# A change to a kernel

A Trainium2 kernel in raw Bass. Each change is traced through the code before it is run; then its result is given, and at the end why.

## The inputs

From the reference program:

~~~python
kernel_name = 'mk_prb_d1_jaxref_r4_e9b5a7'
_drawn_inputs = setup_inputs
def setup_inputs(seed: int=0):
    np.random.seed(seed)
    _w = jnp.asarray
    def _L0_attn_setup():
        import jax, jax.numpy as jnp
        import numpy as np
        D_MODEL = 256
        N_HEAD = 16
        SEQ = 512
        BATCH = 2
        key = jax.random.key(seed)
        x = jax.random.normal(key, (BATCH, SEQ, D_MODEL), dtype=jnp.float32)
        return {'x': x}
    _L0_attn_in = _L0_attn_setup()
    def _L0_ffn_setup():
        import jax, jax.numpy as jnp
        import numpy as np
        LORA_DIM = 16
        LORA_TOKEN_INDEX = 1
        B, S, D, H = (4, 512, 256, 1024)
        key = jax.random.key(seed)
        ks = jax.random.split(key, 6)
        x = jax.random.normal(ks[0], (B, S, D), dtype=jnp.float32)
        W1 = jax.random.normal(ks[1], (H, D), dtype=jnp.float32) * 0.02
        b1 = jnp.zeros((H,), dtype=jnp.float32)
        W2 = jax.random.normal(ks[2], (D, H), dtype=jnp.float32) * 0.02
        b2 = jnp.zeros((D,), dtype=jnp.float32)
        scale = jnp.asarray(0.001, dtype=jnp.float32)
        return {'x': x, 'W1': W1, 'b1': b1, 'W2': W2, 'b2': b2, 'scale': scale}
    _L0_ffn_in = _L0_ffn_setup()
    _d = {'L0_attn_x': _L0_attn_in['x'], 'L0_ffn_W1': _L0_ffn_in['W1'], 'L0_ffn_b1': _L0_ffn_in['b1'], 'L0_ffn_W2': _L0_ffn_in['W2'], 'L0_ffn_b2': _L0_ffn_in['b2'], 'L0_ffn_scale': _L0_ffn_in['scale']}
    _x0 = _d['L0_attn_x']
    _d['L0_attn_x'] = jax.random.normal(jax.random.fold_in(jax.random.key(seed), 1), (8, 1024, 256), dtype=_x0.dtype)
    del _x0
    return _d
def setup_inputs(seed=0):
    import zlib
    import numpy as np
    out = dict(_drawn_inputs(seed))
    spreads = {'L0_ffn_b1': (0.0, 0.313), 'L0_ffn_b2': (0.0, 0.1)}
    factors = {}
    for name, (base, spread) in spreads.items():
        noise = np.random.default_rng([zlib.crc32(name.encode()), seed]).standard_normal(out[name].shape)
        drawn = base * np.exp(spread * noise) if base else spread * noise
        out[name] = jnp.asarray(drawn.astype(out[name].dtype))
    for name, factor in factors.items():
        out[name] = (out[name] * factor).astype(out[name].dtype)
    return out
~~~

## The kernel

This version passes the check below.

~~~python
from contextlib import ExitStack
import concourse.bass as bass
from concourse import mybir
FP32 = mybir.dt.float32
FP32R = mybir.dt.float32r
FP16 = mybir.dt.float16
I32 = mybir.dt.int32
ALU = mybir.AluOpType
ACT = mybir.ActivationFunctionType
B, S, D, HID = 8, 1024, 256, 1024
P = 128
HEADS, HD = 16, 16
NT = S // P
DT = D // P
MT = HID // P
BANK = 512
GH = 4
GROUPS = HEADS // GH
VW = 32
QSCALE = 1024.0
EXP_SCALE = HD ** -0.5 / QSCALE ** 2
EPS = 1e-5
CHUNK = 512
NLORA = 4
SLOTS = [
    [(0, 0, 512)],
    [(1, 128, 384), (3, 384, 128)],
    [(0, 512, 512)],
    [(2, 256, 256), (6, 768, 256)],
    [(1, 512, 512)],
    [(4, 512, 512)],
    [(2, 512, 512)],
    [(5, 640, 384), (7, 896, 128)],
    [(3, 512, 512)],
]
NS = len(SLOTS)
HALF0_DONE = 4
SLOTS_SEQ = NS * GROUPS
LEAD = 2
RING = 3
assert all(sum(n for _, _, n in segs) == BANK for segs in SLOTS)
assert sum(n for segs in SLOTS for _, _, n in segs) == sum(S - P * kb for kb in range(NT))
def columns(slot):
    at = 0
    for kb, q0, n in SLOTS[slot]:
        yield kb, q0, n, at, q0 == kb * P
        at += n
DIAG = [any(c[4] for c in columns(i)) for i in range(NS)]
DIAG_BEFORE = [sum(DIAG[:i]) for i in range(NS + 1)]
DIAG_GROUP = DIAG_BEFORE[NS]
def masks_until(slot):
    return slot // NS * DIAG_GROUP + DIAG_BEFORE[slot % NS]
TILES_0, TILES = 2 * LEAD, 2 * SLOTS_SEQ
MASKS_0, MASKS = masks_until(LEAD), DIAG_GROUP * GROUPS
FFN_CHUNKS = S // CHUNK
XT_USES = 4
TB = CHUNK // P
USES_0 = XT_USES
USES = FFN_CHUNKS * (MT + TB) + 2 * GROUPS + XT_USES
GELUS = FFN_CHUNKS * MT
STACK_DMAS = 1 + GH
STORE_DMAS = 3
HEAD_ROWS = 4 * HD
CONST_DMAS = 3
CHAIN = 53
CHAIN_0 = 20
def attention_ffn(nc, x, w1t, w2t, b1, b2, scale, out):
    ctx = ExitStack()
    with ctx:
        def sb(name, shape, dt=FP32):
            return ctx.enter_context(nc.sbuf_tensor(name, shape, dt))
        def pb(name, shape):
            return ctx.enter_context(nc.psum_tensor(name, shape, FP32))
        def sem(name):
            return ctx.enter_context(nc.semaphore(name))
        k_dram = nc.dram_tensor("k_dram", [B, HEADS, HD, 2, S], FP16, kind="Internal").ap()
        q_dram = nc.dram_tensor("q_dram", [B, HEADS, HD, 2, 2, S], FP16, kind="Internal").ap()
        even_dram = nc.dram_tensor("even_dram", [B, 2 * NLORA, D], FP32, kind="Internal").ap()
        q_stack = sb("q_stack", [P, 2, 2, S], FP16)
        k_stack = sb("k_stack", [P, 2, GH, S], FP16)
        probs = sb("probs", [P, RING, GH, BANK])
        v_ones = sb("v_ones", [P, NT, HEADS, VW])
        xn = sb("xn", [P, NT, D])
        xt_w2 = sb("xt_w2", [P, DT * S])
        xt = xt_w2[:, :].rearrange("p (t s) -> p t s", t=DT)
        w2 = xt_w2[:, :].rearrange("p (t o) -> p t o", t=MT)
        w1 = sb("w1", [P, DT, HID])
        xt_hi = sb("xt_hi", [P, DT, S], FP32R)
        xt_lo = sb("xt_lo", [P, DT, S], FP32R)
        xt_pair = sb("xt_pair", [P, 2, DT, S], FP16)
        w1_hi = sb("w1_hi", [P, DT, HID], FP32R)
        w1_lo = sb("w1_lo", [P, DT, HID], FP32R)
        w2_hi = sb("w2_hi", [P, MT, D], FP32R)
        w2_lo = sb("w2_lo", [P, MT, D], FP32R)
        gelu = sb("gelu", [P, 2, CHUNK])
        g_hi = sb("g_hi", [P, MT, CHUNK], FP32R)
        g_lo = sb("g_lo", [P, MT, CHUNK], FP32R)
        even = sb("even", [P, 2 * NLORA, D])
        odd = sb("odd", [P, DT, 2 * NLORA])
        acc = sb("acc", [P, NT, D])
        o_sb = sb("o_sb", [P, 2, BANK])
        rden = sb("rden", [P, TB, GH, 1])
        o_norm = sb("o_norm", [P, TB, GH * HD])
        stats = sb("stats", [P, NT, 6])
        mean_var = sb("mean_var", [P, NT, 2])
        var_eps = sb("var_eps", [P, NT, 1])
        rstd = sb("rstd", [P, NT, 1])
        newton = sb("newton", [P, NT, 1])
        ident = sb("ident", [P, P])
        b1_sb = sb("b1_sb", [P, MT])
        b2_sb = sb("b2_sb", [P, D])
        scale_sb = sb("scale_sb", [P, 1])
        scores = pb("scores", [P, 2, 2 * BANK])
        o_ps = pb("o_ps", [P, 2, BANK])
        work = pb("work", [P, 2, BANK])
        consts_in = sem("consts_in")
        b1_in = sem("b1_in")
        ident_zero, ident_made = sem("ident_zero"), sem("ident_made")
        stack_zeroed, v_ones_made = sem("stack_zeroed"), sem("v_ones_made")
        x_in = [sem("x_in0"), sem("x_in1")]
        acc_in, w1_in, w2_in = sem("acc_in"), sem("w1_in"), sem("w2_in")
        stacks_in = [sem("stacks_in0"), sem("stacks_in1")]
        even_out, even_in, out_stored = sem("even_out"), sem("even_in"), sem("out_stored")
        pair_out = [sem(f"pair_out{t}") for t in range(DT)]
        scores_ready, exp_done, masked, pv_done = sem("scores_ready"), sem("exp_done"), sem("masked"), sem("pv_done")
        o_evac = [sem("o_evac0"), sem("o_evac1")]
        work_ready = sem("work_ready")
        work_free = [sem("work_free0"), sem("work_free1")]
        g_split = sem("g_split")
        w1_ready, w2_ready = sem("w1_ready"), sem("w2_ready")
        xn_ready, pair_ready, xt_split, v_ready = sem("xn_ready"), sem("pair_ready"), sem("xt_split"), sem("v_ready")
        acc_done = sem("acc_done")
        chain = sem("chain")
        block = ctx.enter_context(nc.Block())
        def over_sequences(eng, sequence):
            with eng.Fori(0, B - 1) as b:
                sequence(b, False)
            sequence(B - 1, True)
        def worked_out(eng, value):
            return value if isinstance(value, int) else eng.to_reg(value)
        @block.sync
        def _(sp):
            def load_x(b):
                for half in range(2):
                    blocks = slice(NT // 2 * half, NT // 2 * (half + 1))
                    sp.dma_start(xn[:, blocks, :], x[b, :, :].rearrange("(t p) d -> p t d", p=P)[:, blocks, :])\
                      .then_inc(x_in[half], 16)
            def load_acc(b, half):
                blocks = slice(TB * half, TB * (half + 1))
                sp.dma_start(acc[:, blocks, :], x[b, :, :].rearrange("(t p) d -> p t d", p=P)[:, blocks, :])\
                  .then_inc(acc_in, 16)
            def store_acc(b, half):
                blocks = slice(TB * half, TB * (half + 1))
                sp.wait_ge(acc_done, 2 * b + half + 1)
                sp.dma_start(out[b, :, :].rearrange("(t p) d -> p t d", p=P)[:, blocks, :], acc[:, blocks, :])\
                  .then_inc(out_stored, 16)
            def load_w1():
                sp.dma_start(w1[:, :, :], w1t.rearrange("(t p) h -> p t h", p=P)).then_inc(w1_in, 16)
            def load_w2():
                sp.dma_start(w2, w2t.rearrange("(t p) o -> p t o", p=P)).then_inc(w2_in, 16)
            def exchange_even(b):
                sp.dma_start(even_dram[b, :, :], xn[1:1 + 4 * NLORA:2, 0, :]).then_inc(even_out, 16)
                sp.wait_ge(even_out, 16 * b + 16)
                sp.dma_start(even[:, :, :], even_dram[b, :, :].partition_broadcast(P)).then_inc(even_in, 16)
            def store_pair(b, t):
                heads = slice(HEADS // DT * t, HEADS // DT * (t + 1))
                sp.dma_start(k_dram[b, heads, :, :, :].rearrange("h c a s -> (h c) a s"),
                             xt_pair[:, :, t, :]).then_inc(pair_out[t], 16)
                for half in range(2):
                    sp.dma_start(q_dram[b, heads, :, :, half, :].rearrange("h c a s -> (h c) a s"),
                                 xt_pair[:, half, t, :].unsqueeze(1).broadcast_to([P, 2, S])).then_inc(pair_out[t], 16)
            def load_stacks(b, g):
                sp.dma_start(q_stack[:, g % 2, :, :],
                             q_dram[b, GH * g:GH * (g + 1), :, :, :, :].rearrange("(u h) c a e s -> (h c a e) u s", h=2))\
                  .then_inc(stacks_in[g % 2], 16)
                for j in range(GH):
                    sp.dma_start(k_stack[HEAD_ROWS * (j % 2):HEAD_ROWS * (j % 2 + 1), g % 2, j, :],
                                 k_dram[b, GH * g + j, :, :, :].rearrange("c a s -> (c a) s").unsqueeze(1)
                                 .broadcast_to([2 * HD, 2, S])).then_inc(stacks_in[g % 2], 16)
            load_x(0)
            sp.dma_start(scale_sb[:, :], scale.partition_broadcast(P)).then_inc(consts_in, 16)
            sp.dma_start(b2_sb[:, :], b2.partition_broadcast(P)).then_inc(consts_in, 16)
            sp.dma_start(b1_sb[:, :], b1).then_inc(b1_in, 16)
            load_w1()
            sp.wait_ge(xn_ready, 1)
            exchange_even(0)
            sp.wait_ge(pair_ready, 1)
            store_pair(0, 0)
            sp.wait_ge(pair_out[0], 16 * STORE_DMAS)
            sp.wait_ge(stack_zeroed, 1)
            load_stacks(0, 0)
            load_stacks(0, 1)
            for t in range(1, DT):
                sp.wait_ge(pair_ready, t + 1)
                store_pair(0, t)
            sp.wait_ge(xt_split, 1)
            load_w2()
            for half in range(2):
                load_acc(0, half)
            for t in range(1, DT):
                sp.wait_ge(pair_out[t], 16 * STORE_DMAS)
            def sequence(b, last):
                if not last:
                    sp.wait_ge(v_ready, GROUPS * b + GROUPS)
                    load_x(b + 1)
                sp.wait_ge(scores_ready, TILES * b + 2 * NS)
                load_stacks(b, 2)
                if not last:
                    used, normed = worked_out(sp, b + 1), worked_out(sp, b + 2)
                    sp.wait_ge(w2_ready, used)
                    sp.wait_ge(xn_ready, normed)
                    exchange_even(b + 1)
                    load_w1()
                sp.wait_ge(scores_ready, TILES * b + 4 * NS)
                load_stacks(b, 3)
                if not last:
                    stored, scored = worked_out(sp, 16 * STORE_DMAS * b + 32 * STORE_DMAS), worked_out(sp, TILES * b + 6 * NS)
                    for t in range(DT):
                        sp.wait_ge(pair_ready, DT * b + DT + t + 1)
                        store_pair(b + 1, t)
                    for t in range(DT):
                        sp.wait_ge(pair_out[t], stored)
                    sp.wait_ge(scores_ready, scored)
                    load_stacks(b + 1, 0)
                    sp.wait_ge(xt_split, b + 2)
                    load_w2()
                    sp.wait_ge(scores_ready, TILES * b + TILES + 1)
                    load_stacks(b + 1, 1)
                for half in range(2):
                    store_acc(b, half)
                    if not last:
                        sp.wait_ge(out_stored, 32 * b + 16 * half + 16)
                        load_acc(b + 1, half)
            over_sequences(sp, sequence)
            sp.wait_ge(out_stored, 32 * B)
        @block.gpsimd
        def _(pool):
            pool.memset(k_stack[:, :, :, :].rearrange("p a h s -> p (a h s)").bitcast(FP32), 0.0).then_inc(stack_zeroed, 1)
            pool.memset(ident[:, :], 0.0).then_inc(ident_zero, 1)
            pool.memset(v_ones[:, :, :, HD:HD + 1], 1.0)
            pool.memset(v_ones[:, :, :, HD + 1:VW], 0.0).then_inc(v_ones_made, 1)
            pool.wait_ge(ident_zero, 1)
            pool.affine_select(out=ident[:, :], in_=ident[:, :], compare_op=ALU.not_equal, fill=1.0, base=0,
                               pattern=[[-1, P]], channel_multiplier=1).then_inc(ident_made, 1)
            def mask(b, slot):
                i = slot % NS
                if not DIAG[i]:
                    return
                exps = worked_out(pool, TILES * b + 2 * slot + 2)
                pool.wait_ge(ident_made, 1)
                pool.wait_ge(exp_done, exps)
                for _, _, _, at, diagonal in columns(i):
                    if diagonal:
                        blk = probs[:, slot % RING, :, at:at + P]
                        last = pool.affine_select(out=blk, in_=blk, compare_op=ALU.is_ge, fill=0.0, base=0,
                                                  pattern=[[0, GH], [1, P]], channel_multiplier=-1)
                last.then_inc(masked, 1)
            for slot in range(LEAD):
                mask(0, slot)
            def sequence(b, last):
                for slot in range(LEAD, SLOTS_SEQ if last else SLOTS_SEQ + LEAD):
                    mask(b, slot)
            over_sequences(pool, sequence)
        @block.scalar
        def _(act):
            def exps(b, slot):
                for half in range(2):
                    act.wait_ge(scores_ready, TILES * b + 2 * slot + half + 1)
                    act.activation(probs[:, slot % RING, 2 * half:2 * half + 2, :].rearrange("p h q -> p (h q)"),
                                   scores[:, half, :], ACT.Exp, scale=EXP_SCALE).then_inc(exp_done, 1)
            def gelus(b, c):
                for m in range(MT):
                    use = use_of(b, "ffn1", c, m)
                    act.wait_ge(work_ready, USES_0 + USES * b + use + 1)
                    if m >= 2:
                        act.wait_ge(g_split, GELUS * b + MT * c + m - 1)
                    act.activation(gelu[:, m % 2, :], work[:, use % 2, :], ACT.Gelu,
                                   bias=b1_sb[:, m:m + 1]).then_inc(work_free[use % 2], 1)
            for slot in range(LEAD):
                exps(0, slot)
            act.wait_ge(b1_in, 16)
            def sequence(b, last):
                for slot in range(SLOTS_SEQ):
                    if not last or slot + LEAD < SLOTS_SEQ:
                        exps(b, slot + LEAD)
                    if slot in FFN1_AFTER:
                        gelus(b, FFN1_AFTER.index(slot))
            over_sequences(act, sequence)
        @block.tensor
        def _(pe):
            def bank_for(b, use):
                pe.wait_ge(work_free[use % 2], (USES_0 + USES * b) // 2 + use // 2 if isinstance(b, int)
                           else b * (USES // 2) + USES_0 // 2 + use // 2)
                return use % 2
            def score_tile(b, slot, half):
                g, i = slot // NS % GROUPS, slot % NS
                if i == 0 and half == 0:
                    loads = 16 * STACK_DMAS * (slot // NS // 2 + 1)
                    pe.wait_ge(stacks_in[g % 2], 2 * 16 * STACK_DMAS * b + loads)
                for j in (2 * half, 2 * half + 1):
                    for kb, q0, n, at, _ in columns(i):
                        last = pe.matmul(scores[:, half, (j % 2) * BANK + at:(j % 2) * BANK + at + n],
                                         k_stack[:, g % 2, j, kb * P:(kb + 1) * P],
                                         q_stack[:, g % 2, j // 2, q0:q0 + n], start=at == 0, stop=True,
                                         skip_group_check=True)
                last.then_inc(scores_ready, 1)
            def times_v(b, slot):
                g, i = slot // NS, slot % NS
                if i == 0:
                    pe.wait_ge(v_ready, GROUPS * b + g + 1)
                pe.wait_ge(exp_done, TILES * b + 2 * slot + 2)
                if DIAG[i]:
                    pe.wait_ge(masked, MASKS * b + masks_until(slot + 1))
                for kb, q0, n, at, _ in columns(i):
                    half = q0 // BANK
                    if kb == 0 and g:
                        pe.wait_ge(o_evac[half], GROUPS * b + g)
                    for j in range(GH):
                        last = pe.matmul(o_ps[VW * j:VW * (j + 1), half, q0 % BANK:q0 % BANK + n],
                                         v_ones[:, kb, GH * g + j, :], probs[:, slot % RING, j, at:at + n],
                                         start=kb == 0, stop=True, skip_group_check=True)
                last.then_inc(pv_done, 1)
            def ffn1(b, c):
                tok = slice(CHUNK * c, CHUNK * (c + 1))
                if c == 0:
                    pe.wait_ge(w1_ready, b + 1)
                    pe.wait_ge(xt_split, b + 1)
                for m in range(MT):
                    hid = slice(P * m, P * (m + 1))
                    bank = bank_for(b, use_of(b, "ffn1", c, m))
                    passes = [(w, xx, t) for t in range(DT) for w, xx in ((w1_hi, xt_hi), (w1_hi, xt_lo), (w1_lo, xt_hi))]
                    for n, (w, xx, t) in enumerate(passes):
                        last = pe.matmul(work[:, bank, :], w[:, t, hid], xx[:, t, tok],
                                         start=n == 0, stop=n == len(passes) - 1)
                    last.then_inc(work_ready, 1)
            def ffn2(b, c, tb):
                if tb == 0:
                    pe.wait_ge(w2_ready, b + 1)
                    pe.wait_ge(g_split, GELUS * b + MT * (c + 1))
                tok = slice(P * tb, P * (tb + 1))
                bank = bank_for(b, use_of(b, "ffn2", c, tb))
                passes = [(gg, w, m) for m in range(MT) for gg, w in ((g_hi, w2_hi), (g_hi, w2_lo), (g_lo, w2_hi))]
                for n, (gg, w, m) in enumerate(passes):
                    last = pe.matmul(work[:, bank, 0:D], gg[:, m, tok], w[:, m, :],
                                     start=n == 0, stop=n == len(passes) - 1)
                last.then_inc(work_ready, 1)
            def transpose_o(b, g, half):
                pe.wait_ge(o_evac[half], GROUPS * b + g + 1)
                bank = bank_for(b, use_of(b, "o", g, half))
                for t in range(TB):
                    last = pe.transpose(work[:, bank, P * t:P * (t + 1)], o_sb[:, half, P * t:P * (t + 1)], ident[:, :])
                last.then_inc(work_ready, 1)
            def transpose_xn(b, u):
                if isinstance(b, int) and b < 0:
                    bank = u % 2
                    if u >= 2:
                        pe.wait_ge(work_free[bank], u // 2)
                    pe.wait_ge(xn_ready, 1)
                else:
                    bank = bank_for(b, use_of(b, "xn", u))
                    pe.wait_ge(xn_ready, b + 2)
                for t in range(BANK // P):
                    last = pe.transpose(work[:, bank, P * t:P * (t + 1)],
                                        xn[:, 4 * (u % 2) + t, P * (u // 2):P * (u // 2 + 1)], ident[:, :])
                last.then_inc(work_ready, 1)
            pe.wait_ge(ident_made, 1)
            for u in range(XT_USES):
                transpose_xn(-1, u)
            for slot in range(LEAD):
                for half in range(2):
                    if slot:
                        pe.wait_ge(exp_done, 2 * slot + half - 1)
                    score_tile(0, slot, half)
            def sequence(b, last):
                for slot in range(SLOTS_SEQ):
                    ahead = slot + LEAD if not last or slot + LEAD < SLOTS_SEQ else None
                    for half in range(2):
                        if ahead is not None:
                            pe.wait_ge(exp_done, TILES * b + 2 * ahead + half - 1)
                            score_tile(b, ahead, half)
                        if half == (slot in FFN1_AFTER):
                            times_v(b, slot)
                    for what, *arg in EXTRAS[slot]:
                        if what == "ffn1":
                            ffn1(b, *arg)
                        elif what == "ffn2":
                            ffn2(b, *arg)
                        elif what == "o":
                            transpose_o(b, *arg)
                        elif not last:
                            transpose_xn(b, *arg)
            over_sequences(pe, sequence)
        @block.vector
        def _(dve):
            steps = [0]
            def link(base, ins):
                steps[0] += 1
                ins.then_inc(chain, 1)
                dve.wait_ge(chain, base + steps[0])
            def ln_stats(base, b):
                for t in range(NT):
                    if t % (NT // 2) == 0:
                        dve.wait_ge(x_in[t // (NT // 2)], 16 * b + 16)
                    ins = dve.bn_stats(stats[:, t, :], xn[:, t, :])
                steps[0] += 1
                ins.then_inc(chain, 1)
                count = worked_out(dve, base + steps[0])
                dve.wait_ge(v_ones_made, 1)
                dve.wait_ge(chain, count)
                for t in range(NT):
                    ins = dve.bn_aggr(mean_var[:, t, :], stats[:, t, :])
                link(base, ins)
            def ln_rstd(base):
                link(base, dve.tensor_scalar(var_eps[:, :, :], mean_var[:, :, 1:2], EPS, None, ALU.add))
                link(base, dve.tensor_scalar(newton[:, :, :].bitcast(I32), var_eps[:, :, :].bitcast(I32), 1, None,
                                             ALU.logical_shift_right))
                link(base, dve.tensor_scalar(rstd[:, :, :].bitcast(I32), newton[:, :, :].bitcast(I32), -1.0,
                                             float(0x5F3759DF), ALU.mult, ALU.add))
                for _ in range(3):
                    link(base, dve.scalar_tensor_tensor(newton[:, :, :], rstd[:, :, :], -0.5, rstd[:, :, :], ALU.mult, ALU.mult))
                    link(base, dve.tensor_tensor(newton[:, :, :], newton[:, :, :], var_eps[:, :, :], ALU.mult))
                    link(base, dve.scalar_tensor_tensor(rstd[:, :, :], newton[:, :, :], 1.5, rstd[:, :, :], ALU.add, ALU.mult))
            def ln_apply():
                for t in range(NT):
                    ins = dve.tensor_scalar(xn[:, t, :], xn[:, t, :], mean_var[:, t, 0:1], rstd[:, t, :],
                                            ALU.subtract, ALU.mult)
                ins.then_inc(xn_ready, 1)
            def evac_xt(ready, u, bank):
                dve.wait_ge(work_ready, ready)
                dve.tensor_copy(xt[:, u // 2, BANK * (u % 2):BANK * (u % 2 + 1)], work[:, bank, :])\
                   .then_inc(work_free[bank], 1)
            def split_pair(base, b, t, free):
                dve.wait_ge(work_free[1], free)
                dve.wait_ge(work_free[0], free)
                if not (isinstance(b, int) and b == 0):
                    dve.wait_ge(pair_out[t], 16 * STORE_DMAS * b)
                link(base, dve.tensor_scalar(xt_pair[:, 0, t, :], xt[:, t, :], QSCALE, None, ALU.mult))
                dve.scalar_tensor_tensor(xt_pair[:, 1, t, :], xt[:, t, :], QSCALE, xt_pair[:, 0, t, :],
                                         ALU.mult, ALU.subtract).then_inc(pair_ready, 1)
            def split(base, hi, lo, full, done):
                link(base, dve.tensor_copy(hi, full))
                dve.tensor_tensor(lo, full, hi.bitcast(FP32), ALU.subtract).then_inc(done, 1)
            def scale_odd(base):
                rows = xt[:, :, 2:2 + 4 * NLORA:2]
                link(base, dve.tensor_scalar(odd[:, :, :], rows, scale_sb[:, 0:1], None, ALU.mult))
            def split_xt(base):
                split(base, xt_hi[:, :, :], xt_lo[:, :, :], xt, xt_split)
            def copy_v(g):
                dve.tensor_copy(v_ones[:, :, GH * g:GH * (g + 1), 0:HD],
                                xn[:, :, GH * HD * g:GH * HD * (g + 1)].rearrange("p t (h d) -> p t h d", h=GH))\
                   .then_inc(v_ready, 1)
            def add_m1(base, b):
                dve.wait_ge(w1_in, 16 * b + 16)
                dve.wait_ge(even_in, 16 * b + 16)
                for t in range(DT):
                    for i in range(NLORA):
                        part = w1[:, t, D * i:D * (i + 1)]
                        ins = dve.scalar_tensor_tensor(part, even[:, i, :], odd[:, t, i:i + 1], part, ALU.mult, ALU.add)
                link(base, ins)
                split(base, w1_hi[:, :, :], w1_lo[:, :, :], w1[:, :, :], w1_ready)
            def add_m2(base, b):
                dve.wait_ge(w2_in, 16 * b + 16)
                step = HID // D
                cols = D // NLORA
                w2_v = w2.rearrange("p (c t) o -> p c t o", t=DT)
                for t in range(DT):
                    for i in range(NLORA):
                        part = w2_v[:, :, t, cols * i:cols * (i + 1)]
                        ins = dve.scalar_tensor_tensor(
                            part, even[:, NLORA + i, :].rearrange("p (a c) -> p c a", c=step),
                            odd[:, t, NLORA + i:NLORA + i + 1], part, ALU.mult, ALU.add)
                link(base, ins)
                split(base, w2_hi[:, :, :], w2_lo[:, :, :], w2, w2_ready)
            def evac_o(b, g, half):
                slots = NS * g + (HALF0_DONE if half == 0 else NS)
                dve.wait_ge(pv_done, SLOTS_SEQ * b + slots)
                dve.tensor_copy(o_sb[:, half, :], o_ps[:, half, :]).then_inc(o_evac[half], 1)
            def add_o(base, b, g, half):
                use = use_of(b, "o", g, half)
                dve.wait_ge(work_ready, USES_0 + USES * b + use + 1)
                o_t = work[:, use % 2, :].rearrange("p (t h c) -> p t h c", t=TB, h=GH)
                link(base, dve.reciprocal(rden[:, :, :, :], o_t[:, :, :, HD:HD + 1]))
                norm = o_norm[:, :, :].rearrange("p t (h c) -> p t h c", h=GH)
                ins = dve.tensor_tensor(norm, o_t[:, :, :, 0:HD], rden[:, :, :, :].broadcast_to([P, TB, GH, HD]), ALU.mult)
                ins.then_inc(work_free[use % 2], 1)
                dve.wait_ge(work_free[use % 2], freed(b, use))
                part = acc[:, TB * half:TB * (half + 1), GH * HD * g:GH * HD * (g + 1)]
                return dve.tensor_tensor(part, part, o_norm[:, :, :], ALU.add)
            def freed(b, use):
                return b * (USES // 2) + (USES_0 // 2 + use // 2 + 1)
            def split_gelu(base, b, c):
                for m in range(MT):
                    use = use_of(b, "ffn1", c, m)
                    dve.wait_ge(work_free[use % 2], freed(b, use))
                    split(base, g_hi[:, m, :], g_lo[:, m, :], gelu[:, m % 2, :], g_split)
            def add_ffn(b, c, tb):
                use = use_of(b, "ffn2", c, tb)
                dve.wait_ge(work_ready, USES_0 + USES * b + use + 1)
                part = acc[:, TB * c + tb, :]
                dve.tensor_tensor(part, part, work[:, use % 2, 0:D], ALU.add).then_inc(work_free[use % 2], 1)
                dve.wait_ge(work_free[use % 2], freed(b, use))
            ln_stats(0, 0)
            ln_rstd(0)
            ln_apply()
            for u in range(XT_USES):
                evac_xt(u + 1, u, u % 2)
                if u % 2:
                    split_pair(0, 0, u // 2, u // 2 + 1)
            dve.wait_ge(xn_ready, 1)
            for g in range(GROUPS):
                copy_v(g)
            dve.wait_ge(consts_in, 32)
            scale_odd(0)
            split_xt(0)
            add_m1(0, 0)
            assert steps[0] == CHAIN_0, steps[0]
            def sequence(b, last):
                steps[0] = 0
                base = CHAIN_0 + CHAIN * b
                dve.wait_ge(xt_split, b + 1)
                add_m2(base, b)
                for slot in range(SLOTS_SEQ):
                    g, i = slot // NS, slot % NS
                    if i == HALF0_DONE - 1:
                        evac_o(b, g, 0)
                    if i == NS - 1:
                        evac_o(b, g, 1)
                    if slot == SLOTS_SEQ - 1 and not last:
                        copy_v(GROUPS - 1)
                    for what, *arg in EXTRAS[slot]:
                        if what == "ffn1":
                            split_gelu(base, b, *arg)
                        elif what == "ffn2":
                            add_ffn(b, *arg)
                        elif what == "o":
                            total = add_o(base, b, *arg)
                            if arg[0] == GROUPS - 1:
                                total.then_inc(acc_done, 1)
                            else:
                                link(base, total)
                        elif not last:
                            use = use_of(b, "xn", *arg)
                            evac_xt(USES_0 + USES * b + use + 1, *arg, use % 2)
                            if arg[0] % 2:
                                split_pair(base, b + 1, arg[0] // 2, freed(b, use))
                                if arg[0] == XT_USES - 1:
                                    scale_odd(base)
                    if slot == ADD_B2:
                        dve.wait_ge(acc_in, 32 * b + 32)
                        link(base, dve.tensor_tensor(acc[:, :, :], acc[:, :, :],
                                                     b2_sb[:, :].unsqueeze(1).broadcast_to([P, NT, D]), ALU.add))
                    if not last:
                        if slot == LN_STATS:
                            ln_stats(base, b + 1)
                        if slot == LN_RSTD:
                            ln_rstd(base)
                        if slot == LN_APPLY:
                            ln_apply()
                        if slot == SPLIT_XT:
                            split_xt(base)
                        if slot == ADD_M1:
                            add_m1(base, b + 1)
                        if slot == COPY_V:
                            for gg in range(GROUPS - 1):
                                copy_v(gg)
                assert last or steps[0] == CHAIN, steps[0]
            over_sequences(dve, sequence)
FFN1_AFTER = [4, 23]
FFN2_AFTER = [[5, 9, 13, 17], [24, 28, 31, 35]]
EXTRAS = [[] for _ in range(SLOTS_SEQ)]
for _g in range(GROUPS):
    EXTRAS[NS * _g + 6].append(("o", _g, 0))
    EXTRAS[min(NS * (_g + 1), SLOTS_SEQ - 1)].append(("o", _g, 1))
for _c, _s in enumerate(FFN1_AFTER):
    EXTRAS[_s].append(("ffn1", _c))
    for _t, _after in enumerate(FFN2_AFTER[_c]):
        EXTRAS[_after].insert(0 if _after == SLOTS_SEQ - 1 else len(EXTRAS[_after]), ("ffn2", _c, _t))
for _u in range(XT_USES):
    EXTRAS[2 * NS + 1 + _u].append(("xn", _u))
ADD_B2 = 4
LN_STATS, LN_RSTD, LN_APPLY = NS + 2, NS + 4, NS + 6
SPLIT_XT, ADD_M1, COPY_V = 25, 29, 32
assert SPLIT_XT > FFN1_AFTER[-1]
def _uses():
    order = []
    for extras in EXTRAS:
        for what, *arg in extras:
            order += [("ffn1", *arg, m) for m in range(MT)] if what == "ffn1" else [(what, *arg)]
    return order
USE = {last: {key: n for n, key in enumerate(k for k in _uses() if not (last and k[0] == "xn"))} for last in (False, True)}
assert len(USE[False]) == USES and USES % 2 == 0 and USES_0 % 2 == 0
def use_of(b, *key):
    return USE[isinstance(b, int) and b == B - 1][key]
def kernel(**inputs):
    import numpy as np
    import concourse.bacc as bacc
    from concourse.bass_utils import run_bass_kernel_spmd
    nc = bacc.Bacc("TRN2", target_bir_lowering=False, num_devices=1)
    arrays = {
        "x": np.ascontiguousarray(inputs["L0_attn_x"]),
        "w1t": np.ascontiguousarray(np.transpose(inputs["L0_ffn_W1"])),
        "w2t": np.ascontiguousarray(np.transpose(inputs["L0_ffn_W2"])),
        "b1": np.ascontiguousarray(np.transpose(np.reshape(inputs["L0_ffn_b1"], (MT, P)))),
        "b2": np.reshape(inputs["L0_ffn_b2"], (D,)),
        "scale": np.reshape(inputs["L0_ffn_scale"], (1,)),
    }
    args = [nc.dram_tensor(n, a.shape, mybir.dt.from_np(a.dtype), kind="ExternalInput").ap() for n, a in arrays.items()]
    args.append(nc.dram_tensor("out", (B, S, D), FP32, kind="ExternalOutput").ap())
    attention_ffn(nc, *args)
    r = run_bass_kernel_spmd(nc, [arrays], core_ids=[0])
    return r.results[0]["out"]
~~~

## The check

Each version is built for the chip and then run in the instruction-level simulator with its race detector on. The run must end, and the outputs must be finite and agree with the reference within bounds. A version can fail by a data race, a semaphore race, a deadlock, NaN or inf, wrong values, a read of memory that it has not written, or a refusal by the build. The simulator fills memory that was never written with NaN and refuses most reads of bytes that still belong to an earlier tile.

## Change 1, to the kernel above

~~~diff
--- before.py
+++ after.py
@@ -333,17 +333,19 @@
                         last = pe.matmul(work[:, bank, :], w[:, t, hid], xx[:, t, tok],
                                          start=n == 0, stop=n == len(passes) - 1)
                     last.then_inc(work_ready, 1)
-            def ffn2(b, c, tb):
-                if tb == 0:
+            def ffn2(b, c, tb, part):
+                if tb == 0 and part == 0:
                     pe.wait_ge(w2_ready, b + 1)
                     pe.wait_ge(g_split, GELUS * b + MT * (c + 1))
                 tok = slice(P * tb, P * (tb + 1))
-                bank = bank_for(b, use_of(b, "ffn2", c, tb))
+                bank = bank_for(b, use_of(b, "ffn2", c, tb)) if part == 0 else use_of(b, "ffn2", c, tb) % 2
                 passes = [(gg, w, m) for m in range(MT) for gg, w in ((g_hi, w2_hi), (g_hi, w2_lo), (g_lo, w2_hi))]
-                for n, (gg, w, m) in enumerate(passes):
+                for n in range(len(passes) // 2 * part, len(passes) // 2 * (part + 1)):
+                    gg, w, m = passes[n]
                     last = pe.matmul(work[:, bank, 0:D], gg[:, m, tok], w[:, m, :],
                                      start=n == 0, stop=n == len(passes) - 1)
-                last.then_inc(work_ready, 1)
+                if part == 1:
+                    last.then_inc(work_ready, 1)
             def transpose_o(b, g, half):
                 pe.wait_ge(o_evac[half], GROUPS * b + g + 1)
                 bank = bank_for(b, use_of(b, "o", g, half))
@@ -531,7 +533,8 @@
                         if what == "ffn1":
                             split_gelu(base, b, *arg)
                         elif what == "ffn2":
-                            add_ffn(b, *arg)
+                            if arg[2] == 1:
+                                add_ffn(b, *arg[:2])
                         elif what == "o":
                             total = add_o(base, b, *arg)
                             if arg[0] == GROUPS - 1:
@@ -565,8 +568,8 @@
                                 copy_v(gg)
                 assert last or steps[0] == CHAIN, steps[0]
             over_sequences(dve, sequence)
-FFN1_AFTER = [4, 23]
-FFN2_AFTER = [[5, 9, 13, 17], [24, 28, 31, 35]]
+FFN1_AFTER = [3, 21]
+FFN2_AFTER = [[4, 5, 7, 8, 10, 11, 13, 14], [22, 23, 25, 26, 28, 29, 31, 32]]
 EXTRAS = [[] for _ in range(SLOTS_SEQ)]
 for _g in range(GROUPS):
     EXTRAS[NS * _g + 6].append(("o", _g, 0))
@@ -574,18 +577,21 @@
 for _c, _s in enumerate(FFN1_AFTER):
     EXTRAS[_s].append(("ffn1", _c))
     for _t, _after in enumerate(FFN2_AFTER[_c]):
-        EXTRAS[_after].insert(0 if _after == SLOTS_SEQ - 1 else len(EXTRAS[_after]), ("ffn2", _c, _t))
+        EXTRAS[_after].insert(0 if _after == SLOTS_SEQ - 1 else len(EXTRAS[_after]), ("ffn2", _c, _t // 2, _t % 2))
 for _u in range(XT_USES):
-    EXTRAS[2 * NS + 1 + _u].append(("xn", _u))
-ADD_B2 = 4
-LN_STATS, LN_RSTD, LN_APPLY = NS + 2, NS + 4, NS + 6
-SPLIT_XT, ADD_M1, COPY_V = 25, 29, 32
+    EXTRAS[(15, 16, 17, 18)[_u]].append(("xn", _u))
+ADD_B2 = 3
+LN_STATS, LN_RSTD, LN_APPLY = 8, 10, 12
+SPLIT_XT, ADD_M1, COPY_V = 23, 27, 32
 assert SPLIT_XT > FFN1_AFTER[-1]
 def _uses():
     order = []
     for extras in EXTRAS:
         for what, *arg in extras:
-            order += [("ffn1", *arg, m) for m in range(MT)] if what == "ffn1" else [(what, *arg)]
+            if what == "ffn1":
+                order += [(what, *arg, m) for m in range(MT)]
+            elif what != "ffn2" or arg[2] == 0:
+                order.append((what, *arg[:2]))
     return order
 USE = {last: {key: n for n, key in enumerate(k for k in _uses() if not (last and k[0] == "xn"))} for last in (False, True)}
 assert len(USE[False]) == USES and USES % 2 == 0 and USES_0 % 2 == 0
~~~

### Trace

1. The diff, in order.
 - `ffn2` on PE gains `part`. Part 0 takes the waits and the bank, part 1 recomputes the bank, each part issues half of the passes, and `work_ready` rises only in part 1.
 - The DVE dispatch calls `add_ffn` only when `arg[2] == 1`.
 - `FFN1_AFTER` becomes [3, 21]; `FFN2_AFTER` becomes eight slots per chunk.
 - The EXTRAS entries of ffn2 become ("ffn2", c, t // 2, t % 2).
 - The xn transposes move from slots 19..22 to 15..18.
 - `ADD_B2` is 3; LN_STATS, LN_RSTD, LN_APPLY are 8, 10, 12; SPLIT_XT is 23, ADD_M1 27, COPY_V stays 32.
 - `_uses` counts an ffn2 once, at part 0. This renumbers the `work` banks and the `work_free`/`work_ready` values.

2. Split of the accumulation. `passes` has 8 * 3 = 24 entries. Part 0 runs n = 0..11 with start at n = 0; part 1 runs n = 12..23 with stop at n = 23. Could another use take the same `work` bank in between? The pairs sit at (4,5), (7,8), (10,11), (13,14), (22,23), (25,26), (28,29), (31,32). The "o" entries sit at 6, 9, 15, 18, 24, 27, 33, 35. None falls after part 0 and before part 1. Score and `o_ps` matmuls in the gap write other PSUM tensors in other banks. TensorE's matmuls complete in program order according to the Trainium skill's PSUM page, so one increment on the last pass of part 1 covers both halves.

3. Numbering of the uses, b = 0, not last.
 - Slot 3: ffn1 chunk 0, uses 0..7.
 - Slot 4: ffn2 (0,0), use 8. Slot 6: o(0,0), use 9. Slot 7: ffn2 (0,1), use 10. Slot 9: o(0,1), use 11.
 - Slot 10: use 12. Slot 13: use 13.
 - Slot 15: o(1,0) was appended first, so it is use 14; xn 0 is use 15.
 - Slot 16: xn 1, use 16. Slot 17: xn 2, use 17.
 - Slot 18: o(1,1), use 18; xn 3, use 19.
 - Slot 21: ffn1 chunk 1, uses 20..27. Then 28, o 29, 30, o 31, 32, 33, o 34, o 35.
 The total is 36, which equals USES = 2 * 12 + 8 + 4, so the assert holds. The key for ffn2 is `(what, *arg[:2])`, and `use_of(b, "ffn2", c, tb)` matches it.

4. Early slots on the first trip. Does anything stop before slot 15? At slot 3 DVE runs `evac_o(b, 0, 0)`, waiting for `pv_done` 4. PE issues `times_v` of slot 3 before its extras. Then `split_gelu` follows ACT's `gelus`, which sits after exps of slot 5; PE issues both score tiles of slot 5 before ffn1. `ADD_B2` at 3 waits for `acc_in` 32, met by the two prologue loads. At slot 4 ffn2 waits for `w2_ready` 1 and `g_split` 8, both given by DVE already. At slot 5 `add_ffn` waits for `work_ready` 4 + 8 + 1 = 13, reached by part 1 in that slot. These progress.

5. Layer norm at 8, 10, 12. `load_x(1)` waits for `v_ready` 4, reached in the prologue. Does the load overwrite rows still being read by the exchange? `sp.wait_ge(even_out, 16 * b + 16)` precedes it on SP. The prologue transposes of `xn` were confirmed through `work_ready` by `evac_xt`. The `x_in` waits are 32 at b = 0, both met. `ln_apply` at slot 12 gives `xn_ready` 2, which `transpose_xn` at slot 15 wants. The number of links is unchanged, since neither ffn2 nor the moves add a link.

6. `xt_w2` reuse. The first `evac_xt` at slot 15 overwrites the w2 bytes. `add_m2` and its split were issued on DVE at the start of the sequence, and PE reads `w2_hi`/`w2_lo`, not `w2`. PE could not have delivered ffn2 results before `w2_ready`, so the readers are finished.

7. `split_pair` after xn 1. Is its wait still met? The call is `split_pair(base, b + 1, arg[0] // 2, freed(b, use))`, with use = 16. `freed(0, 16)` = 0 + (2 + 8 + 1) = 11. The body waits
 `dve.wait_ge(work_free[1], free)` and `dve.wait_ge(work_free[0], free)`.
 Bank 0: 2 from the prologue plus uses 0, 2, 4, 6, 8, 10, 12, 14, 16 = 9, giving 11. That is met once this `evac_xt` completes.
 Bank 1: 2 plus uses 1, 3, 5, 7, 9, 11, 13, 15 = 8, giving 10. The eleventh increment belongs to use 17.

8. Who frees use 17? It is xn 2 at slot 17, and its increment is `.then_inc(work_free[bank], 1)` inside `evac_xt`, issued by DVE later than the wait in slot 16. DVE waits for its own later instruction. PE can fill bank 1 for use 17, but it never increments `work_free`; ACT increments only for ffn1 uses, the next of which in bank 1 is use 21, and PE cannot reach it past unfreed uses. Nothing else can supply the count.

9. Cross-check against the earlier numbering. There, xn 0 and xn 1 were uses 16 and 17: slots 4..18 held 8 ffn1, 4 ffn2 and 4 "o". `freed(0, 17)` = 11, and use 16 and use 17 each bring their bank to 11. An even use for xn 0 made one number fit both banks. Now only 3 "o" uses precede it, so xn 0 is odd.

10. The second pair: xn 3, use 19, free = 2 + 9 + 1 = 12. Use 18 (o(1,1)) brings bank 0 to 12 and use 19 brings bank 1 to 12. That one would be met, but DVE never gets there.

11. Remaining moves. SPLIT_XT 23 comes after `split_gelu` of slot 21, which implies that ffn1 chunk 1 has been read out. `split_gelu` for chunk 1 rewrites `g_hi` after `add_ffn` at slot 14 has confirmed chunk 0's last reads. No race stands out before slot 16.

12. Weighing. The self-wait in slot 16 of sequence 0 depends on no timing: `work_free[1]` stays at 10 and 11 is required. PE, ACT, Pool and SP then run dry behind DVE. No fault found is met sooner, and the split accumulation itself is sound. The forecast is a hang.

Verdict before the run: it deadlocks (chance of passing: 2 in 100).

### Result

The version deadlocked.

~~~text
DeadlockException: Deadlock detected!
simulate(): machine quiescent with 8 timeline(s) still parked — deadlock:
  Core 0: ACT waits for PE, PE waits for DVE, DVE waits for ACT.
  The program has branches, so an instruction said to be still to come may never run.
  Core 0: ACT is stuck at I-756 (Activation, kernel.py:269): scores_ready (Sem118) is 42 and must be >= 43. PE I-1172 (Matmult, kernel.py:302) adds 1 on each pass of its loop, and PE is stuck in that loop at I-1786; 139 more instructions would add to it.
  Core 0: PE is stuck at I-1786 (RegisterAlu, just before kernel.py:353): o_evac1 (Sem123) is 1 and must be >= 2. DVE I-3440 (TensorCopy, kernel.py:479) adds 1 on each pass of its loop, and DVE is stuck in that loop at I-3586; 7 more instructions would add to it.
  Core 0: DVE is stuck at I-3586 (EventSemaphore, just before kernel.py:439): work_free1 (Sem126) is 10 and must be >= 11. ACT I-588 (Activation, kernel.py:277) adds 1 on each pass of its loop, and ACT is stuck in that loop at I-756; 33 more instructions would add to it.
  Core 0: PL is stuck at I-410 (TensorScalarAffineSelect, kernel.py:255): exp_done (Sem119) is 42 and must be >= 44. ACT I-550 (Activation, kernel.py:269) adds 1 on each pass of its loop, and ACT is stuck in that loop at I-756; 139 more instructions would add to it.
  Core 0: SP is stuck at I-4011 (FusedRegOps, just before kernel.py:167): pair_ready (Sem131) is 2 and must be >= 3. DVE I-359
~~~

## Trying a fix

Steps 7 and 8 found it: the message's `work_free1` at 10, needing 11, is `split_pair` demanding `freed(0, 16)` of both banks. Each `evac_xt` copy needs its own use's count on its own bank; xn 2 and xn 3, uses 17 and 19, share bank 1.

~~~diff
--- before.py
+++ after.py
@@ -428,11 +428,10 @@
                                             ALU.subtract, ALU.mult)
                 ins.then_inc(xn_ready, 1)
-            def evac_xt(ready, u, bank):
+            def evac_xt(ready, u, bank, free):
                 dve.wait_ge(work_ready, ready)
                 dve.tensor_copy(xt[:, u // 2, BANK * (u % 2):BANK * (u % 2 + 1)], work[:, bank, :])\
                    .then_inc(work_free[bank], 1)
-            def split_pair(base, b, t, free):
-                dve.wait_ge(work_free[1], free)
-                dve.wait_ge(work_free[0], free)
+                dve.wait_ge(work_free[bank], free)
+            def split_pair(base, b, t):
                 if not (isinstance(b, int) and b == 0):
                     dve.wait_ge(pair_out[t], 16 * STORE_DMAS * b)
@@ -506,7 +505,7 @@
             ln_apply()
             for u in range(XT_USES):
-                evac_xt(u + 1, u, u % 2)
+                evac_xt(u + 1, u, u % 2, u // 2 + 1)
                 if u % 2:
-                    split_pair(0, 0, u // 2, u // 2 + 1)
+                    split_pair(0, 0, u // 2)
             dve.wait_ge(xn_ready, 1)
             for g in range(GROUPS):
@@ -544,7 +543,7 @@
                         elif not last:
                             use = use_of(b, "xn", *arg)
-                            evac_xt(USES_0 + USES * b + use + 1, *arg, use % 2)
+                            evac_xt(USES_0 + USES * b + use + 1, *arg, use % 2, freed(b, use))
                             if arg[0] % 2:
-                                split_pair(base, b + 1, arg[0] // 2, freed(b, use))
+                                split_pair(base, b + 1, arg[0] // 2)
                                 if arg[0] == XT_USES - 1:
                                     scale_odd(base)
~~~

Each `evac_xt` now waits for the count that its own copy brings: 10, 11, 11 and 12 for uses 15, 16, 17 and 19 in the first sequence. DVE has issued every needed increment, so the self-wait ends, and both halves are written before `split_pair` reads them. The chain count and use numbers stay. The risk is a later fault behind slot 16; the moved `split_xt`, `add_m1` and weight reloads appear ordered, so passing is likely. Chance of passing: 88 in 100.

The patched version passed the check.

The run confirms that the moved schedule and the split accumulation pass with the patched `evac_xt`; the patched version was not run on a chip. The patch cures the fault and keeps the change. It gives up an overlap: each pair's first copy completes before DVE turns to the next. Respacing the xn entries in `EXTRAS` could mend it too. In the forecast, "DVE has issued every needed increment" is false: ACT supplies those of ffn1 uses, which `split_gelu` has awaited.

## Why change 1 failed

The rule that decides comes from the code: a wait that only a later instruction of its own engine can meet never ends, so a chip would hang too (not run).

What protected these lines was the numbering. With the even use first and the odd use next to it, both uses brought their banks to one count, so a single `free` served both waits. The change kept the shared count and lost the even start.

The trace in hindsight. The forecast of a hang was right. Step 7 decided it, and step 8 found the supplier on DVE behind the wait; both hold. The recount gives the same 36 uses, the same banks, and 11 and 12 for the two pairs. The message settles that DVE passed the earlier slots, as steps 4 and 5 held, and that PE got beyond filling use 17, as step 8 allowed. Where the message says that DVE waits for ACT, the ACT instruction is a gelu: its next one on bank 1 is for use 21, which PE, stopped at slot 18 behind DVE, has not filled. The parts of steps 2 and 11 that concern later slots are not reached by the failing run; the patched version passed the check with them unchanged.

To carry over. When moved work renumbers uses that alternate between two banks, recompute every wait that applies one use's count to both banks, since an odd use's count is reached on the other bank by the use before it, and an even use's only by the use after it: the wait ends only if that neighbour can be freed without passing this wait (the second pair, uses 17 and 19, fits because use 18 is freed between them). Check also that the increment it needs is not issued later on the waiting engine.
